# Token embedding, rotary attention and mixture-of-experts feed-forward for a batch

A Trainium2 kernel in raw Bass, and a series of changes to it. Each change is traced through the code, then its result is given.

All engines run one program of steps, which all but SP divide into 16 slots, and tables such as `FRONT` and `POST` give the slots of most stages of a batch. PE makes scores, transposes and products in PSUM; the Vector and Activation engines split operands into high and low parts, take maxima and exponentials and empty the banks; Pool gathers embeddings and sends token rows. The first six batches are routed: their rows go to `sorted_rows` in DRAM, and SP fetches blocks of 128 rows for the expert products, while the later batches run every expert and select by a mask. SP also assembles `stacks`, the operands of the scores, from `parts` by DMA. Every order between engines and transfers comes from counted semaphores.

## The inputs

The reference program's inputs, by name, type and shape:

~~~text
x: int32 [8, 256]
L0_tok_embeddings: float32 [8000, 256]
L0_attn_w_qkv: float32 [256, 768]
L0_attn_w_proj: float32 [256, 256]
L0_ffn_gate_w: float32 [8, 256]
L0_ffn_expert_w: float32 [8, 256, 256]
~~~

## The kernel

This version passes the check below. Parts that the changes do not touch are left out, as marked.

~~~python
from contextlib import ExitStack
import numpy as np
import concourse.bass as bass
from concourse import mybir
F32 = mybir.dt.float32
F32R = mybir.dt.float32r
I32 = mybir.dt.int32
U32 = mybir.dt.uint32
ALU = mybir.AluOpType
ACT = mybir.ActivationFunctionType
AX = mybir.AxisListType
P = 128
EPS = 1e-5
RING = 8
STRIP = 32
N_EXP = 8
STACKS = 3
VALS = 3
ROUTED = 6
BLOCKS = ROUTED * 2 + N_EXP - 1
PAIRS = (BLOCKS + 1) // 2
REGION = (ROUTED * 2 + 1) * P
NOWHERE = 1 << 30
# ... lines 24 to 39 left out
def tower(nc, x, emb, w_qkv, w_proj, gate_w, expert_w, rope, ramp, out):
    NB, N, _ = out.shape
    V, D = emb.shape
    HD = rope.shape[3]
    NH = D // HD
    NT = N // P
    C = D // P
    GROUPS = NH // 4
    SCALE = float(HD) ** -0.5
    KS = 3 * HD
    KM = KS + 2
    assert NT == 2 and C == 2 and NH == 16 and HD == 16 and NB % 2 == 0
    with ExitStack() as ctx:
        def sb(name, shape, dt=F32):
            return ctx.enter_context(nc.sbuf_tensor(name, shape, dt))
        def bank(name):
            return ctx.enter_context(nc.psum_tensor(name, [P, 512], F32))
        def sem(name):
            return ctx.enter_context(nc.semaphore(name))
# ... lines 59 to 85 left out
        ROW = 2 * D + 4
        with ExitStack() as late:
            def over(name, shape, dt=F32):
                return late.enter_context(nc.sbuf_tensor(name, shape, dt))
# ... lines 90 to 114 left out
        Q_LOW, Q_HIGH, K_HIGH, K_LOW = range(4)
        with nc.sbuf_tensor("ew_raw", [P, C, N_EXP * D], F32) as ew_raw:
# ... lines 117 to 158 left out
        sorted_rows = nc.dram_tensor("sorted_rows", [N_EXP * REGION, ROW], F32, kind="Internal").ap()
        def pair_of_banks(name):
            return ctx.enter_context(nc.psum_tensor(name, [P, 2, 512], F32))
# ... lines 162 to 183 left out
        t_ps, exp_ok, o_ps, o_ok = map(sem, "t_ps exp_ok o_ps o_ok".split())
        ot_ps, ors_ok, on_ok, ont_ps, oh_ok, ol_ok, proj_ps, h1_ok = map(
            sem, "ot_ps ors_ok on_ok ont_ps oh_ok ol_ok proj_ps h1_ok".split())
        g_stats, g_moments, g_var, g_rstd, g_normed, base_ok = map(
            sem, "g_stats g_moments g_var g_rstd g_normed base_ok".split())
        yt_ps, yh_ok, yl_ok, gate_ps, gate_ok, gatet_ps, score_ok, top_ok, at_ok, mask_ok = map(
            sem, "yt_ps yh_ok yl_ok gate_ps gate_ok gatet_ps score_ok top_ok at_ok mask_ok".split())
        exp_ps, acc_ok, res_ok, out_ok = map(sem, "expert_ps acc_ok res_ok out_ok".split())
        upper_ok, every_ok, blank_ok, row_ids_ok = map(sem, "upper_ok every_ok blank_ok row_ids_ok".split())
        place_ps, place_ok, placed_ok, ends_ok, row_no_ok, row_at_ok = map(
            sem, "place_ps place_ok placed_ok ends_ok row_no_ok row_at_ok".split())
        blank_at_ok, plan_ok, blanks_out, more_blanks_out = map(
            sem, "blank_at_ok plan_ok blanks_out more_blanks_out".split())
        rows_out = [sem("rows_out0"), sem("rows_out1")]
        block_in = [sem(f"block_in{i}") for i in range(3)]
        bt_ps, bh_ok, bl_ok, block_ps, block_ok = map(sem, "bt_ps bh_ok bl_ok block_ps block_ok".split())
        routed_out = [sem("routed_out0"), sem("routed_out1")]
        SLOTS = 16
        VISITS = 8
        UNITS = 8
        FRONT = dict(stats=-8, norm=-6, x=-5, x_low=-4, qk0=-3, qk1=-1, rotate0=-2, rotate1=0, t0=1, low0=2, t1=3, low1=4, v=5)
        EARLY = dict(stats=-8, norm=-6, x=-5, x_low=-4, qk0=-3, qk1=-2, rotate0=-2, rotate1=-1, t0=0, low0=1, t1=1, low1=2, v=3)
        SECOND = dict(stats=-13, norm=-13, x=-12, x_low=-11, qk0=-10, qk1=-9, rotate0=-9, rotate1=-8, t0=-6, low0=-5, t1=-5,
                      low1=-4, v=-3)
        POST = dict(o0=2, o1=4, norm0=3, norm1=5, on=6, o_low=7, proj=8, residual=9, stats=10, g_norm=11,
                    y=12, y_low=13, gate=14, gate_t=15, choose=15)
        QUICK = dict(POST, o_low=6, proj=7, residual=8, stats=8, g_norm=9, y=10, y_low=10, gate=11, gate_t=12, choose=12)
        LAST = dict(o0=2, o1=2, norm0=3, norm1=3, on=4, o_low=5, proj=6, residual=7, stats=7, g_norm=8,
                    y=9, y_low=10, gate=11, gate_t=12, choose=12)
        def early(k):
            return k < 4
        def front(k, what):
            table = SECOND if k == 1 else EARLY if early(k) else FRONT
            return SLOTS * (k - 2) + table[what]
        def post(k, what):
            return SLOTS * (k + 1) + (LAST if last(k) else QUICK if k == ROUTED - 1 else POST)[what]
        def batches(when, what, g):
            return [k for k in range(NB) if when(k, what) == g]
        def here(b, k):
            return 0 <= b + k < NB
        def steps(step):
            for b in range(-3, NB + 2):
                step(b, b % 2)
        def front_bank(k, t):
            return e_bank if early(k) and t == 1 else f_bank
        def first(b):
            return b == -2
        def second(b):
            return b == -1
        def score_pair(b, v):
            return t_pair if b == 0 and v % 2 else s_pair
        def maxima_slot(b):
            return 9 if b < 3 else 11
        def place(h):
            return 64 * (h % 2), h // 2
        def head(h):
            return 8 * (h % 2) + h // 2
        expert_banks = [e_bank, f_bank] + s_bank
        turn_bank = [f_bank, e_bank]
        def routed(b):
            return b < ROUTED
        def place_at(b):
            return SLOTS * (b + 1) + 13 if b == ROUTED - 1 else SLOTS * (b + 2) + 2
        TURNS = (5, 7, 9, 11, 13, 15, 16, 17, 18, 19, 20)
        def turn_at(m):
            return SLOTS * (NB - 1) + TURNS[m]
        def product_at(m):
            return turn_at(m + 1)
        PLAN = 17
        def blocks_of(m):
            return range(2 * m, min(2 * m + 2, BLOCKS))
        def fetches(m):
            return sum(16 * len(blocks_of(i)) for i in range(m % 3, m + 1, 3))
        def sent(m):
            return sum(16 * len(blocks_of(i)) for i in range(m % 2, m + 1, 2))
        def unit_in(b, s):
            slots = tuple(range(4, 12)) if b == NB else tuple(range(0, NH, 2))
            return slots.index(s) if s in slots else None
        def last(b):
            return b == NB - 1
        def tight(b):
            return b in (ROUTED - 1, NB - 1)
        def strips_bank(b, t):
            return t_bank[0] if last(b) and t == 1 else m_bank
        def wait(engine, semaphore, value):
            if value > 0:
                engine.wait_ge(semaphore, value)
        block = ctx.enter_context(nc.Block())
        @block.sync
        def _(sp):
# ... lines 274 to 277 left out
            sp.dma_start(rope_sb[:, :, :, :], rope).then_inc(rope_in, 16)
            sp.dma_start(tables[:, :], ramp).then_inc(rope_in, 16)
            sp.dma_start(gw_raw[:, :, :], gate_w).then_inc(gw_in, 16)
            for b in range(2):
                sp.wait_ge(gathered[b], 16 * NT)
            sp.dma_start(wp_raw, w_proj.rearrange("(c p) n -> p c n", p=P)).then_inc(wp_in, 16)
            def maximum(b, u):
                wait(sp, mt_ok, b * 2 + u + 1)
                for half in range(2):
                    r = 64 * half + KS
                    sp.dma_start(stacks[b % STACKS][r:r + 2, 4 * u:4 * u + 4, 0, :].bitcast(F32),
                                 max_rows[8 * half:8 * half + 8, u, :].bitcast(F32)).then_inc(m_in[u], 16)
            def restack(b):
                wait(sp, qkl_ok, b * NT + NT)
                wait(sp, t_ps, (b - STACKS) * NH + NH)
                for half in range(2):
                    r = 64 * half
                    both = stacks[b % STACKS][r:r + KS:3, :, :, :].bitcast(F32)
                    sp.dma_start(both.rearrange("d j k n -> d j (k n)"),
                                 parts[:, half, Q_HIGH:K_HIGH + 1, :].bitcast(F32)).then_inc(stack_in, 16)
                    for i, (q_part, k_part) in enumerate(((Q_LOW, K_HIGH), (Q_HIGH, K_LOW))):
                        for k, part in enumerate((q_part, k_part)):
                            sp.dma_start(stacks[b % STACKS][r + i + 1:r + KS:3, :, k, :].bitcast(F32),
                                         parts[:, half, part, :].bitcast(F32)).then_inc(stack_in, 16)
            def send_blanks():
                sp.wait_ge(blank_ok, 2)
                sp.wait_ge(blank_at_ok, 1)
                for e in range(N_EXP // 2, N_EXP):
                    row = sp.value_load(blank_at[0:1, e:e + 1], min_val=0, max_val=N_EXP * REGION - P)
                    sp.dma_start(sorted_rows[bass.ds(row, P), :], blank[:, :]).then_inc(more_blanks_out, 16)
            def fetch(m):
                if m == 0:
                    sp.wait_ge(plan_ok, PLAN)
                    sp.wait_ge(ew_l_ok, 8)
                    sp.wait_ge(blanks_out, 16 * N_EXP // 2)
                    sp.wait_ge(more_blanks_out, 16 * N_EXP // 2)
                    for i in range(2):
                        sp.wait_ge(rows_out[i], 16 * NT * ROUTED // 2)
                if m >= 3:
                    sp.wait_ge(routed_out[(m - 3) % 2], sent(m - 3))
                for j in blocks_of(m):
                    row = sp.value_load(block_row[0:1, j:j + 1], min_val=0, max_val=N_EXP * REGION - P)
                    sp.dma_start(fetched[m % 3][j % 2], sorted_rows[bass.ds(row, P), :]).then_inc(block_in[m % 3], 16)
            def store(b):
                wait(sp, res_ok, b - ROUTED + 2)
                sp.dma_start(out[b].rearrange("(t p) d -> p t d", p=P), res[:, :, :]).then_inc(out_ok, 16)
            def step(b, p):
                if b == NB - 2:
                    wait(sp, t_ps, b * NH)
                    sp.dma_start(ew_raw[:, :, :], expert_w).then_inc(ew_in, 16)
                if here(b, 0):
                    maximum(b, 1)
                if here(b, 2):
                    restack(b + 2)
                if here(b, 1):
                    maximum(b + 1, 0)
                if b == NB - 1:
                    for m in range(PAIRS):
                        fetch(m)
                if b == NB - 2:
                    send_blanks()
                if here(b, -2) and not routed(b - 2):
                    store(b - 2)
            sp.wait_ge(ones_ok, 1)
            def ones_rows(i):
                for half in range(2):
                    r = 64 * half + KS
                    sp.dma_start(stacks[i][r:r + 2, :, 1, :].bitcast(F32), ones[:, :]).then_inc(ones_in, 16)
            for i in range(STACKS):
                ones_rows(i)
            steps(step)
            sp.wait_ge(out_ok, 16 * (NB - ROUTED + 1))
            for m in (PAIRS - 2, PAIRS - 1):
                sp.wait_ge(routed_out[m % 2], sent(m))
        @block.gpsimd
        def _(pool):
# ... lines 354 to 363 left out
            def upper_triangle():
                pool.wait_ge(pool_filled, 3)
                g.affine_select(out=upper[:, :], in_=upper[:, :], compare_op=ALU.is_ge, fill=0.0, base=0,
                                pattern=[[1, P]], channel_multiplier=-1).then_inc(upper_ok, 1)
            def number_rows(b):
                wait(pool, rows_out[b % 2], 16 * NT * (b // 2))
                g.tensor_scalar(row_ids[b % 2], tab_ids[:, b * NT:(b + 1) * NT].rearrange("p (t o) -> p t o", o=1)
                                .broadcast_to([P, NT, ROW - 2 * D]), 0.0, None, ALU.add).then_inc(row_ids_ok, 1)
# ... lines 372 to 379 left out
            def make_blank():
                g.memset(blank[:, 0:2 * D], 0.0).then_inc(blank_ok, 1)
                g.memset(blank[:, 2 * D:ROW].bitcast(I32), NOWHERE).then_inc(blank_ok, 1)
            def send_blanks():
                pool.wait_ge(blank_ok, 2)
                pool.wait_ge(blank_at_ok, 1)
                for e in range(N_EXP // 2):
                    g.indirect_dma_start(sorted_rows, bass.IndirectOffsetOnAxis(ap=blank_at[:, e:e + 1], axis=0),
                                         blank[:, :], None, bounds_check=N_EXP * REGION - 1,
                                         oob_is_err=False).then_inc(blanks_out, 16)
            def send_results(m):
                wait(pool, block_ok, m + 1)
# ... lines 392 to 396 left out
            def gather(b):
                for j in range(b * NT, (b + 1) * NT):
                    pool.wait_ge(h_zero, b + 1)
                    g.indirect_dma_start(h0[:, j, :], None, emb, bass.IndirectOffsetOnAxis(ap=ids[:, j:j + 1], axis=0),
                                         bounds_check=V - 1, oob_is_err=False).then_inc(gathered[b], 16)
            def f_rs_of(b):
                wait(pool, f_moments, b * NT + NT)
                g.tensor_scalar(f_ve[:, :], f_mv[:, :, 1], EPS, None, ALU.add).then_inc(f_var, 1)
                wait(pool, f_var, b + 1)
                g.tensor_tensor(f_rs[:, :], f_ve[:, :], neg_half[:, :], ALU.pow).then_inc(f_rstd, 1)
# ... lines 407 to 412 left out
            def g_rs_of(b):
                wait(pool, g_moments, b * NT + NT)
                g.tensor_scalar(g_ve[:, :], g_mv[:, :, 1], EPS, None, ALU.add).then_inc(g_var, 1)
                wait(pool, g_var, b + 1)
                g.tensor_tensor(g_rs[:, :], g_ve[:, :], neg_half[:, :], ALU.pow).then_inc(g_rstd, 1)
            def residuals(b):
                wait(pool, g_normed, b * NT + NT)
                if b >= 2 and routed(b - 2):
                    wait(pool, rows_out[b % 2], 16 * NT * (b // 2))
                g.tensor_tensor(base[b % 2], h1[:, :, :], yn[b % 2], ALU.add).then_inc(base_ok, 1)
            def finish(b):
                wait(pool, acc_ok, (b - ROUTED) * 16 + 17)
                wait(pool, out_ok, (b - ROUTED) * 16 + 16)
                g.tensor_tensor(res[:, :, :], acc[:, 0, :, :], acc[:, 1, :, :], ALU.add).then_inc(res_ok, 1)
            def expert_weights(ks):
                for k in ks:
                    pool.wait_ge(ew_h_ok, k + 1)
                    w = slice(k % 4 * 2 * D, (k % 4 + 1) * 2 * D)
                    g.tensor_tensor(ew_l[:, k // 4, w], ew_raw[:, k // 4, w], ew_h[:, k // 4, w].bitcast(F32),
                                    ALU.subtract).then_inc(ew_l_ok, 1)
            def gate_weights():
                pool.wait_ge(gw_h_ok, 1)
                g.tensor_tensor(gw_parts[:, :, 1, :], gw_raw[:, :, :], gw_parts[:, :, 0, :].bitcast(F32),
                                ALU.subtract).then_inc(gw_l_ok, 1)
            def step(b, p):
                for s in range(SLOTS):
# ... lines 439 to 463 left out
                        gather(3)
                    if s == 6 and b in (-1, 0):
                        gather(2 * b + 6)
                        gather(2 * b + 7)
                    if s == 6 and b == -1:
                        gate_weights()
                    if b == NB - 2 and 6 <= s < 14:
                        expert_weights([s - 6])
                    if b == NB - 2 and s == 0:
                        make_blank()
                if b == NB + 1:
                    finish(b - 2)
            gather(0)
            gather(1)
            steps(step)
        @block.tensor
        def _(pe):
            mm = nc.tensor.matmul
            tr = nc.tensor.transpose
            def product(o, xh, xl, wh, wl):
                n = 0
                for c in range(C):
                    for a, w in ((xh, wh), (xl, wh), (xh, wl)):
                        m = mm(o, a(c), w(c), start=(n == 0), stop=(n == 3 * C - 1))
                        n += 1
                return m
# ... lines 490 to 514 left out
            def qk_transpose(b, t):
                if early(b):
                    wait(pe, roped, b * 2 * NT + 2 * t + 2)
                elif t == 0:
                    wait(pe, roped, b * 2 * NT + 2 * NT)
                else:
                    wait(pe, qkh_ok, b * NT + 1)
                    wait(pe, qkl_ok, b * NT + 1)
                wait(pe, rotated, b * NT + t + 1)
                for i in range(4):
                    m = tr(front_bank(b, t)[:, i * P:(i + 1) * P], qk[:, t, i, :, :].rearrange("p d j -> p (d j)"),
                           ident[:, :])
                m.then_inc(qkt_ps, 1)
            def scores_wait(b, v, half):
                if v == 0:
                    wait(pe, stack_in, b * 160 + 160)
                done = 2 * v - 2 if b == 0 else b * NH + 2 * v
                wait(pe, max_ok, done - half)
            def scores_tile(b, v, half, t):
                r, pair = place(2 * v + half)
                m = mm(score_pair(b, v)[:, half, t * N:(t + 1) * N], stacks[b % STACKS][r:r + KS, pair, 0, t * P:(t + 1) * P],
                       stacks[b % STACKS][r:r + KS, pair, 1, :], start=True, stop=True)
                if t == NT - 1:
                    m.then_inc(s_ps, 1)
            def max_transpose(b, u):
                wait(pe, o_ok, (b - 1) * GROUPS + (4 if u else 1 if maxima_slot(b) == 9 else 2))
                wait(pe, ml_ok, b * 2 + u + 1)
                for t in range(NT):
                    m = tr(o_bank[0:16, N + t * P:N + (t + 1) * P].bitcast(F32R),
                           max_parts[:, u, t, :, :, :].rearrange("p i a j -> p (i a j)"), ident_r[:, :])
                m.then_inc(mt_ps, 1)
            def t_scores_wait(b, v, half):
                if v == 0 and b == 0:
                    pe.wait_ge(ones_in, 96)
                    pe.wait_ge(wp_l_ok, 1)
                    pe.wait_ge(gw_l_ok, 1)
                    pe.wait_ge(max_ok, NH)
                if v % 4 == 0:
                    wait(pe, m_in[v // 4], b * 32 + 32)
                wait(pe, exp_ok, b * NH + 2 * v + half - 1)
            def t_scores_tile(b, v, half, c):
                r, pair = place(2 * v + half)
                m = mm(t_pair[:, half, c * N:(c + 1) * N], stacks[b % STACKS][r:r + KM, pair, 1, c * P:(c + 1) * P],
                       stacks[b % STACKS][r:r + KM, pair, 0, :], start=True, stop=True)
                if c == NT - 1:
                    m.then_inc(t_ps, 1)
            def visit(b, v):
                for half in range(2):
                    if here(b, 0):
                        t_scores_wait(b, v, half)
                    if here(b, 1):
                        scores_wait(b + 1, v, 1 - half)
                    for i in range(NT):
                        if here(b, 0):
                            t_scores_tile(b, v, half, i)
                        if here(b, 1):
                            scores_tile(b + 1, v, 1 - half, i)
            def outs_free(b, g):
                if g == 0:
                    wait(pe, mt_ok, b * 2 + 2)
                elif here(b, 1):
                    wait(pe, mt_ok, b * 2 + 3)
                else:
                    wait(pe, o_ok, b * GROUPS + g)
            def outputs(b, g):
                wait(pe, exp_ok, b * NH + 4 * g + 4)
                if g == 0 or g == 1 and maxima_slot(b + 1) == 9 or g == 2 and maxima_slot(b + 1) == 11:
                    outs_free(b, g)
# ... lines 583 to 634 left out
            def experts(b, p, n):
                banks, k = expert_banks, b - ROUTED
                u, t = n // NT, n % NT
                if k == 0 and n == 0:
                    wait(pe, block_ok, PAIRS)
                ahead = n - len(banks) + 1
                wait(pe, acc_ok, k * 16 + 2 * (ahead if k else max(ahead, 0)) + 1)
                product(banks[n % len(banks)][:, :], lambda c: y_h[p][:, c, t, :], lambda c: y_l[p][:, c, t, :],
                        lambda c: ew_h[:, c, 2 * u * D:2 * (u + 1) * D],
                        lambda c: ew_l[:, c, 2 * u * D:2 * (u + 1) * D]).then_inc(exp_ps, 1)
# ... lines 645 to 659 left out
            def turn_blocks(m):
                if m == 0:
                    pe.wait_ge(plan_ok, PLAN)
                for j in blocks_of(m):
                    columns[j] = pe.value_load(block_column[0:1, j:j + 1], min_val=0, max_val=(N_EXP - 1) * D)
                wait(pe, block_in[m % 3], fetches(m))
                wait(pe, bl_ok, m - 1)
                if m == 0:
                    wait(pe, v_ok, NB)
                if m == 1:
                    wait(pe, row_at_ok, ROUTED)
                for j in blocks_of(m):
                    for c in range(C):
                        k = (j % 2 * C + c) * P
                        i = tr(turn_bank[m % 2][:, k:k + P], fetched[m % 3][j % 2][:, c * P:(c + 1) * P], ident[:, :])
                i.then_inc(bt_ps, 1)
            def block_products(m):
                if m == 0:
                    pe.wait_ge(ew_l_ok, 8)
                    wait(pe, max_ok, NB * NH)
                wait(pe, bl_ok, m + 1)
                wait(pe, block_ok, m - 1)
                for j in blocks_of(m):
                    w = columns.pop(j)
                    i = product(s_bank[m % 2][:, j % 2 * D:(j % 2 + 1) * D],
                                lambda c: block_high[m % 2][:, (j % 2 * C + c) * P:(j % 2 * C + c + 1) * P],
                                lambda c: block_low[m % 2][:, (j % 2 * C + c) * P:(j % 2 * C + c + 1) * P],
                                lambda c: ew_h[:, c, bass.ds(w, D)], lambda c: ew_l[:, c, bass.ds(w, D)])
                i.then_inc(block_ps, 1)
            def step(b, p):
                for s in range(SLOTS):
# ... lines 691 to 719 left out
                    for k in batches(front, "v", g_at):
                        project_v(k)
                    if here(b, -1) and s == 1:
                        outputs(b - 1, 3)
                    if here(b, 0) and s in (5, 9, 13):
                        outputs(b, (s - 5) // 4)
                    for k in range(ROUTED):
                        if g_at == place_at(k):
                            count_places(k)
                    for m in range(PAIRS):
                        if g_at == turn_at(m):
                            turn_blocks(m)
                    for m in range(PAIRS):
                        if g_at == product_at(m):
                            block_products(m)
                    if here(b, -2) and not routed(b - 2) and unit_in(b, s) is not None:
                        experts(b - 2, p, unit_in(b, s))
                    for k in batches(post, "o0", g_at):
                        o_transpose(k, 0)
                        if last(k):
                            o_transpose(k, 1)
                    for k in batches(post, "proj", g_at):
                        if not last(k):
                            out_project(k)
            pe.wait_ge(ident_ok, 1)
# ... lines 745 to 748 left out
        def _(act):
            def copy(o, i):
                return nc.scalar.activation(o, i, ACT.Copy)
            def x_high(b):
                wait(act, xt_ps, b + 1)
                copy(x_h[:, :, :, :].rearrange("p c t n -> p (c t n)"), f_bank[:, :]).then_inc(xh_ok, 1)
            def values(b):
                wait(act, v_ps, b + 1)
                copy(vals[b % VALS][:, :, :, 0:HD], f_bank[:, :].rearrange("p (t h d) -> p t h d", t=NT, h=NH)).then_inc(v_ok, 1)
            def qk_high(b, t):
                wait(act, qkt_ps, b * NT + t + 1)
                wait(act, stack_in, b * 160)
                copy(parts[:, :, Q_HIGH:K_HIGH + 1, t * P:(t + 1) * P].rearrange("p i k n -> p k i n"),
                     front_bank(b, t)[:, :].rearrange("p (k i n) -> p k i n", k=2, i=2)).then_inc(qkh_ok, 1)
            def max_row(b, u):
                wait(act, mt_ps, b * 2 + u + 1)
                copy(max_rows[:, u, :], o_bank[0:16, N:2 * N]).then_inc(mt_ok, 1)
            def exp(b, v):
                if v % 2 == 0:
                    wait(act, o_ps, b * GROUPS + v // 2 - 1)
                for half in range(2):
                    wait(act, t_ps, b * NH + 2 * v + half + 1)
                    nc.scalar.activation(probs[:, (2 * v + half) % RING, :, :].rearrange("p c n -> p (c n)"), t_pair[:, half, :],
                                         ACT.Exp, scale=SCALE).then_inc(exp_ok, 1)
            def outputs(b, g):
                wait(act, o_ps, b * GROUPS + g + 1)
                if g == 0:
                    wait(act, ot_ps, b * NT)
                copy(o_t[:, g, :], o_bank[:, 0:N]).then_inc(o_ok, 1)
            def o_high(b):
                wait(act, ont_ps, b + 1)
                copy(o_h[:, :, :, :].rearrange("p c t n -> p (c t n)"), m_bank[:, :]).then_inc(oh_ok, 1)
            def y_high(b, p):
                wait(act, yt_ps, b + 1)
                copy(y_h[p][:, :, :, :].rearrange("p c t n -> p (c t n)"), m_bank[:, :]).then_inc(yh_ok, 1)
            def block_top(m):
                n = len(blocks_of(m)) * D
                wait(act, bt_ps, m + 1)
                wait(act, block_ps, m - 1)
                copy(block_high[m % 2][:, 0:n], turn_bank[m % 2][:, 0:n]).then_inc(bh_ok, 1)
            def gate_row(b):
                wait(act, gate_ps, b + 1)
                copy(gate_rows[:, :], m_bank[0:2 * N_EXP, 0:N]).then_inc(gate_ok, 1)
            def expert_weights(k):
                if k == 0:
                    act.wait_ge(ew_in, 16)
                w = slice(k % 4 * 2 * D, (k % 4 + 1) * 2 * D)
                copy(ew_h[:, k // 4, w], ew_raw[:, k // 4, w]).then_inc(ew_h_ok, 1)
            def step(b, p):
                for s in range(SLOTS):
# ... lines 799 to 814 left out
                    for k in batches(front, "v", g_at):
                        values(k)
                    if here(b, 1) and s == maxima_slot(b + 1):
                        max_row(b + 1, 0)
                    for k in batches(post, "y", g_at):
                        y_high(k, k % 2)
                    for k in batches(post, "gate", g_at):
                        gate_row(k)
                    for m in range(PAIRS):
                        if g_at == turn_at(m):
                            block_top(m)
                    if b == NB - 2 and 6 <= s < 14:
                        expert_weights(s - 6)
                    if first(b) and s == 4:
                        act.wait_ge(wp_in, 16)
                        copy(wp_h[:, :, :], wp_raw).then_inc(wp_h_ok, 1)
                        act.wait_ge(gw_in, 16)
                        copy(gw_parts[:, :, 0, :], gw_raw[:, :, :]).then_inc(gw_h_ok, 1)
            for c in range(C):
# ... lines 834 to 838 left out
        def _(dve):
# ... lines 840 to 846 left out
            def f_norm_a(b):
                dve.wait_ge(gathered[b], 16 * NT)
                norm_stats(b, lambda t: h0[:, b * NT + t, :], f_st, f_mv, f_stats, f_moments)
# ... lines 850 to 859 left out
            def rotate(b, t):
# ... lines 861 to 866 left out
                swap = front_bank(b, t)[:, :].rearrange("p (h i two) -> p h i two", two=2, i=HD // 2)[:, :, :, ::-1]
                sin = rope_sb[:, t, 1:2, :].broadcast_to([P, 2 * NH, HD]).rearrange("p h (i two) -> p h i two", two=2)
                v.tensor_tensor(rope_b[:, t, :, :].rearrange("p h (i two) -> p h i two", two=2), swap, sin,
                                ALU.mult).then_inc(roped, 1)
            def qk_low(b, t):
                wait(dve, qkh_ok, b * NT + t + 1)
                v.tensor_tensor(parts[:, :, Q_LOW:K_LOW + 1:K_LOW - Q_LOW, t * P:(t + 1) * P].rearrange("p i k n -> p k i n"),
                                front_bank(b, t)[:, :].rearrange("p (k i n) -> p k i n", k=2, i=2),
                                parts[:, :, Q_HIGH:K_HIGH + 1, t * P:(t + 1) * P].rearrange("p i k n -> p k i n").bitcast(F32),
                                ALU.subtract).then_inc(qkl_ok, 1)
            def maximum(b, k):
                for half in (1, 0):
                    wait(dve, s_ps, b * NH + 2 * k + 2 - half)
                    v.tensor_reduce(neg_max[:, k // 4, :, 4 * half + k % 4],
                                    score_pair(b, k)[:, half, :].rearrange("p (t n) -> p t n", t=NT), AX.X, ALU.max,
                                    negate=True).then_inc(max_ok, 1)
            def max_split(b, u):
                wait(dve, max_ok, b * NH + 8 * u + 8)
                whole = neg_max[:, u, :, :].rearrange("p t (i j) -> p t i j", i=2)
                v.tensor_copy(max_parts[:, u, :, :, 0, :], whole).then_inc(mh_ok, 1)
                wait(dve, mh_ok, b * 2 + u + 1)
                v.tensor_tensor(max_parts[:, u, :, :, 1, :], whole,
                                max_parts[:, u, :, :, 0, :].bitcast(F32), ALU.subtract).then_inc(ml_ok, 1)
            def o_norm(b, t):
                wait(dve, ot_ps, b * NT + t + 1)
                o = strips_bank(b, t)[:, :].rearrange("p (h s) -> p h s", s=STRIP)
                v.reciprocal(o_rs[:, t, :], o[:, :, HD]).then_inc(ors_ok, 1)
                wait(dve, ors_ok, b * NT + t + 1)
                v.tensor_tensor(o_n[:, t, :, :], o[:, :, 0:HD],
                                o_rs[:, t, :].rearrange("p (h o) -> p h o", o=1).broadcast_to([P, NH, HD]),
                                ALU.mult).then_inc(on_ok, 1)
            def o_low(b):
                wait(dve, oh_ok, b + 1)
                v.tensor_tensor(o_l[:, :, :, :].rearrange("p c t n -> p (c t n)"), m_bank[:, :],
                                o_h[:, :, :, :].rearrange("p c t n -> p (c t n)").bitcast(F32),
                                ALU.subtract).then_inc(ol_ok, 1)
            def residual(b):
                wait(dve, proj_ps, b + 1)
                wait(dve, base_ok, b)
                for t in range(NT):
                    v.tensor_tensor(h1[:, t, :], m_bank[:, t * D:(t + 1) * D], h0[:, b * NT + t, :],
                                    ALU.add).then_inc(h1_ok, 1)
            def g_norm_a(b):
                wait(dve, h1_ok, b * NT + NT)
                norm_stats(b, lambda t: h1[:, t, :], g_st, g_mv, g_stats, g_moments)
            def g_norm_b(b):
                wait(dve, g_rstd, b + 1)
                for t in range(NT):
                    if t == 0 and b >= 2 and routed(b - 2):
                        wait(dve, rows_out[b % 2], 16 * NT * (b // 2))
                    v.tensor_scalar(yn[b % 2][:, t, :], h1[:, t, :], g_mv[:, t, 0:1], g_rs[:, t:t + 1],
                                    ALU.subtract, ALU.mult).then_inc(g_normed, 1)
            def y_low(b, p):
                wait(dve, yh_ok, b + 1)
                v.tensor_tensor(y_l[p][:, :, :, :].rearrange("p c t n -> p (c t n)"), m_bank[:, :],
                                y_h[p][:, :, :, :].rearrange("p c t n -> p (c t n)").bitcast(F32),
                                ALU.subtract).then_inc(yl_ok, 1)
            def choose(b, p):
                wait(dve, gatet_ps, b + 1)
                both = m_bank[:, N:N + NT * 2 * N_EXP].rearrange("p (t a e) -> p t e a", t=NT, a=2)
                v.tensor_reduce(score[:, :, :], both, AX.X, ALU.add).then_inc(score_ok, 1)
                wait(dve, score_ok, b + 1)
                for t in range(NT):
                    v.max(top[:, t, :], score[:, t, :]).then_inc(top_ok, 1)
                for t in range(NT):
                    wait(dve, top_ok, b * NT + t + 1)
# ... lines 933 to 936 left out
            def find_rows(b):
# ... lines 938 to 947 left out
                wait(dve, placed_ok, b + 1)
                v.tensor_reduce(row_no[:, :], placed[:, :, :], AX.X, ALU.add).then_inc(row_no_ok, 1)
                wait(dve, row_no_ok, b + 1)
                v.tensor_copy(row_at[:, b, :], row_no[:, :]).then_inc(row_at_ok, 1)
            def plan_blocks():
                def per_block(a):
                    return a.rearrange("p (o e) -> p o e", o=1).broadcast_to([P, BLOCKS, N_EXP])
                def per_expert(a, n):
                    return a.rearrange("p (e o) -> p e o", o=1).broadcast_to([P, a.shape[1], n])
                block_no = per_expert(tab_block, N_EXP)
                wait(dve, ends_ok, ROUTED)
                v.tensor_scalar(blank_at[:, :], ends[ROUTED], tab_next, None, ALU.add).then_inc(blank_at_ok, 1)
                v.tensor_tensor(n_rows[:, :], ends[ROUTED], tab_start, ALU.subtract).then_inc(plan_ok, 1)
                dve.wait_ge(plan_ok, 1)
# ... lines 962 to 964 left out
                dve.wait_ge(plan_ok, 2)
                v.tensor_reduce(n_blocks[:, :], fuller[:, :, :], AX.X, ALU.add).then_inc(plan_ok, 1)
                dve.wait_ge(plan_ok, 3)
                v.tensor_tensor(lower[:, :, :], tab_lower.rearrange("p (a e) -> p a e", e=N_EXP),
                                n_blocks[:, :].rearrange("p (o e) -> p o e", o=1).broadcast_to([P, N_EXP, N_EXP]),
                                ALU.mult).then_inc(plan_ok, 1)
                dve.wait_ge(plan_ok, 4)
                v.tensor_reduce(block_end[:, :], lower[:, :, :], AX.X, ALU.add).then_inc(plan_ok, 1)
                dve.wait_ge(plan_ok, 5)
                v.tensor_tensor(block_start[:, :], block_end[:, :], n_blocks[:, :], ALU.subtract).then_inc(plan_ok, 1)
# ... lines 975 to 986 left out
                dve.wait_ge(plan_ok, 12)
                v.tensor_reduce(row_sum[:, :], owned_row[:, :, :], AX.X, ALU.add).then_inc(plan_ok, 1)
                dve.wait_ge(plan_ok, 14)
                v.tensor_scalar(block_row[:, :], row_sum[:, :], n_rows[:, 0:1], None, ALU.add).then_inc(plan_ok, 1)
                v.tensor_reduce(column_sum[:, :], owned_column[:, :, :], AX.X, ALU.add).then_inc(plan_ok, 1)
                dve.wait_ge(plan_ok, 16)
                v.tensor_copy(block_column[:, :], column_sum[:, :]).then_inc(plan_ok, 1)
            def block_rest(m):
                n = len(blocks_of(m)) * D
                wait(dve, bh_ok, m + 1)
                wait(dve, block_ps, m - 1)
                v.tensor_tensor(block_low[m % 2][:, 0:n], turn_bank[m % 2][:, 0:n], block_high[m % 2][:, 0:n].bitcast(F32),
                                ALU.subtract).then_inc(bl_ok, 1)
            def block_result(m):
                n = len(blocks_of(m))
                wait(dve, block_ps, m + 1)
                if m >= 2:
                    wait(dve, routed_out[m % 2], sent(m - 2))
                both = wide_raw[:, 2 * (m % 3) * ROW:2 * (m % 3 + 1) * ROW].rearrange("p (j r) -> p j r", j=2)
                v.tensor_tensor(result[m % 2][:, 0:n, :], s_bank[m % 2][:, 0:n * D].rearrange("p (j d) -> p j d", d=D),
                                both[:, 0:n, D:2 * D], ALU.add).then_inc(block_ok, 1)
            def select(b, p, n):
                banks, k = expert_banks, b - ROUTED
# ... lines 1010 to 1015 left out
                for j in range(2):
# ... lines 1017 to 1023 left out
                    v.scalar_tensor_tensor(out=acc[:, j, t, :], in0=y, scalar=mask[:, p, t, e:e + 1],
                                           in1=base[p][:, t, :] if u == 0 else acc[:, j, t, :],
                                           op0=ALU.mult, op1=ALU.add).then_inc(acc_ok, 1)
            def weights_low(w_l, raw, w_h, done):
                v.tensor_tensor(w_l, raw, w_h.bitcast(F32), ALU.subtract).then_inc(done, 1)
            def qkv_weights_low():
                for c in range(C):
                    dve.wait_ge(wqkv_h_ok, c + 1)
                    weights_low(wqkv_l[:, c, :], wqkv_raw[:, c, :], wqkv_h[:, c, :], wqkv_l_ok)
            def proj_weights_low():
                dve.wait_ge(wp_h_ok, 1)
                weights_low(wp_l[:, :, :], wp_raw, wp_h[:, :, :], wp_l_ok)
            def step(b, p):
                for s in range(SLOTS):
                    g_at = SLOTS * b + s
                    if here(b, 1) and s % 2:
                        maximum(b + 1, s // 2)
                        if s == 7:
                            max_split(b + 1, 0)
                    if here(b, 0) and s == 0:
                        max_split(b, 1)
                    for k in batches(post, "stats", g_at):
                        if not tight(k):
                            g_norm_a(k)
                    for k in batches(post, "g_norm", g_at):
                        g_norm_b(k)
                    if here(b, -2) and not routed(b - 2) and s > 0 and unit_in(b, s - 1) is not None:
                        select(b - 2, p, unit_in(b, s - 1))
                    for k in batches(front, "stats", g_at):
# ... lines 1053 to 1068 left out
                        for k in batches(post, f"norm{t}", g_at):
                            o_norm(k, t)
                    for k in batches(post, "o_low", g_at):
                        o_low(k)
                    for k in batches(post, "residual", g_at):
                        residual(k)
                        if tight(k):
                            g_norm_a(k)
                    for k in batches(post, "y_low", g_at):
                        y_low(k, k % 2)
                    for k in batches(post, "choose", g_at):
                        choose(k, k % 2)
                    for k in range(ROUTED):
                        if g_at == place_at(k):
                            find_rows(k)
                            if k == ROUTED - 1:
                                plan_blocks()
                    for m in range(PAIRS):
                        if g_at == turn_at(m):
                            block_rest(m)
                        if g_at == product_at(m):
                            block_result(m)
            dve.sem_inc(acc_ok, 1)
            for b in range(NB):
                v.memset(h0[:, b * NT:(b + 1) * NT, :], 0.0).then_inc(h_zero, 1)
            v.memset(ones[:, :], 1.0).then_inc(ones_ok, 1)
            dve.wait_ge(ident_ok, 1)
            v.tensor_copy(ident_r[:, :], ident[:, :]).then_inc(identr_ok, 1)
            for i in range(VALS):
                v.memset(vals[i][:, :, :, HD:STRIP], 0.0).then_inc(h_zero, 1)
            dve.wait_ge(h_zero, NB + VALS)
            for i in range(VALS):
                v.memset(vals[i][:, :, :, HD:HD + 1], 1.0).then_inc(filled, 1)
            steps(step)
def kernel(x, L0_tok_embeddings, L0_attn_w_qkv, L0_attn_w_proj, L0_ffn_gate_w, L0_ffn_expert_w):
    import concourse.bacc as bacc
    from concourse.bass_utils import run_bass_kernel_spmd
    def rows(a):
        a = a.reshape(-1, P, *a.shape[1:])
        return np.ascontiguousarray(a.swapaxes(0, 1))
# ... lines 1109 to 1120 left out
    args = [nc.dram_tensor(f"in_{n}", a.shape, mybir.dt.from_np(a.dtype), kind="ExternalInput").ap()
            for n, a in arrays.items()]
    out = nc.dram_tensor("out", (*x.shape, d), F32, kind="ExternalOutput").ap()
# ... lines 1124 to 1127 left out
~~~

## The check

Each version is built for the chip and then run in the instruction-level simulator with its race detector on. The run must end, and the outputs must be finite and agree with the reference within bounds. A version can fail by a data race (a PSUM bank conflict among them), a semaphore race, a deadlock, NaN or inf, wrong values, a read of memory that it has not written, or a refusal by the build. The simulator fills memory that was never written with NaN and refuses most reads of bytes that still belong to an earlier tile.

## Change 1, to the kernel above

~~~diff
--- before.py
+++ after.py
@@ -467,8 +467,8 @@
                         gather(2 * b + 7)
                     if s == 6 and b == -1:
                         gate_weights()
-                    if b == NB - 2 and 6 <= s < 14:
-                        expert_weights([s - 6])
+                    if b == NB - 2 and s >= 8:
+                        expert_weights([s - 8])
                     if b == NB - 2 and s == 0:
                         make_blank()
                 if b == NB + 1:
@@ -525,16 +525,15 @@
                     m = tr(front_bank(b, t)[:, i * P:(i + 1) * P], qk[:, t, i, :, :].rearrange("p d j -> p (d j)"),
                            ident[:, :])
                 m.then_inc(qkt_ps, 1)
-            def scores_wait(b, v, half):
+            def scores_wait(b, v):
                 if v == 0:
                     wait(pe, stack_in, b * 160 + 160)
-                done = 2 * v - 2 if b == 0 else b * NH + 2 * v
-                wait(pe, max_ok, done - half)
+                wait(pe, max_ok, v - 1 if b == 0 else b * VISITS + v)
             def scores_tile(b, v, half, t):
                 r, pair = place(2 * v + half)
                 m = mm(score_pair(b, v)[:, half, t * N:(t + 1) * N], stacks[b % STACKS][r:r + KS, pair, 0, t * P:(t + 1) * P],
                        stacks[b % STACKS][r:r + KS, pair, 1, :], start=True, stop=True)
-                if t == NT - 1:
+                if half == 0 and t == NT - 1:
                     m.then_inc(s_ps, 1)
             def max_transpose(b, u):
                 wait(pe, o_ok, (b - 1) * GROUPS + (4 if u else 1 if maxima_slot(b) == 9 else 2))
@@ -548,7 +547,7 @@
                     pe.wait_ge(ones_in, 96)
                     pe.wait_ge(wp_l_ok, 1)
                     pe.wait_ge(gw_l_ok, 1)
-                    pe.wait_ge(max_ok, NH)
+                    pe.wait_ge(max_ok, VISITS)
                 if v % 4 == 0:
                     wait(pe, m_in[v // 4], b * 32 + 32)
                 wait(pe, exp_ok, b * NH + 2 * v + half - 1)
@@ -562,8 +561,8 @@
                 for half in range(2):
                     if here(b, 0):
                         t_scores_wait(b, v, half)
-                    if here(b, 1):
-                        scores_wait(b + 1, v, 1 - half)
+                    if here(b, 1) and half == 0:
+                        scores_wait(b + 1, v)
                     for i in range(NT):
                         if here(b, 0):
                             t_scores_tile(b, v, half, i)
@@ -676,7 +675,7 @@
             def block_products(m):
                 if m == 0:
                     pe.wait_ge(ew_l_ok, 8)
-                    wait(pe, max_ok, NB * NH)
+                    wait(pe, max_ok, NB * VISITS)
                 wait(pe, bl_ok, m + 1)
                 wait(pe, block_ok, m - 1)
                 for j in blocks_of(m):
@@ -875,13 +874,12 @@
                                 parts[:, :, Q_HIGH:K_HIGH + 1, t * P:(t + 1) * P].rearrange("p i k n -> p k i n").bitcast(F32),
                                 ALU.subtract).then_inc(qkl_ok, 1)
             def maximum(b, k):
-                for half in (1, 0):
-                    wait(dve, s_ps, b * NH + 2 * k + 2 - half)
-                    v.tensor_reduce(neg_max[:, k // 4, :, 4 * half + k % 4],
-                                    score_pair(b, k)[:, half, :].rearrange("p (t n) -> p t n", t=NT), AX.X, ALU.max,
-                                    negate=True).then_inc(max_ok, 1)
+                wait(dve, s_ps, b * VISITS + k + 1)
+                v.tensor_reduce(neg_max[:, k // 4, :, :].rearrange("p t (i j) -> p i t j", i=2)[:, :, :, k % 4],
+                                score_pair(b, k)[:, :, :].rearrange("p i (t n) -> p i t n", t=NT), AX.X, ALU.max,
+                                negate=True).then_inc(max_ok, 1)
             def max_split(b, u):
-                wait(dve, max_ok, b * NH + 8 * u + 8)
+                wait(dve, max_ok, b * VISITS + 4 * u + 4)
                 whole = neg_max[:, u, :, :].rearrange("p t (i j) -> p t i j", i=2)
                 v.tensor_copy(max_parts[:, u, :, :, 0, :], whole).then_inc(mh_ok, 1)
                 wait(dve, mh_ok, b * 2 + u + 1)
~~~

The change replaces the two per-half reductions in `maximum` with one per visit, rescales the `s_ps` and `max_ok` counts to match, and starts Pool's `expert_weights` two slots later. Two things are to be checked: whether the single `s_ps` increment follows all the score tiles of its visit, and whether each rescaled `max_ok` wait still keeps PE from overwriting scores that `maximum` has yet to read.

`visit` takes `half` 0 then 1 and passes `1 - half` to `scores_tile`, so the tiles are issued as half 1 with t 0 and 1, then half 0 with t 0 and 1. The increment sits at `if half == 0 and t == NT - 1`, the fourth tile. Matmuls complete in program order, as the Trainium skill says under "TensorE: Matmul & The Clock Gate", so one `s_ps` count covers all four tiles, and `maximum` waits for `b * VISITS + k + 1`.

In batch 0 odd visits use `t_pair` and even ones `s_pair`. Visit v overwrites visit v - 2, and `v - 1` counts cover reductions 0 to v - 2. Later batches use only `s_pair`, and `b * VISITS + v` covers visit v - 1. Transposed scores enter `t_pair` after 8 counts, `max_split` takes four visits per `u`, and `block_products` awaits the total. Each reduction needs only tiles PE has already issued.

Pool's eight chunks now fill slots 8 to 15. `fetch` and `block_products` still await `ew_l_ok` at 8.

Verdict: it passes the check.

Result: the version passed the check.

## Change 2, to the kernel above

This one passes the check and is taken as given; a later change starts from it.

~~~diff
--- before.py
+++ after.py
@@ -308,7 +308,6 @@
             def fetch(m):
                 if m == 0:
                     sp.wait_ge(plan_ok, PLAN)
-                    sp.wait_ge(ew_l_ok, 8)
                     sp.wait_ge(blanks_out, 16 * N_EXP // 2)
                     sp.wait_ge(more_blanks_out, 16 * N_EXP // 2)
                     for i in range(2):
@@ -823,8 +822,8 @@
                     for m in range(PAIRS):
                         if g_at == turn_at(m):
                             block_top(m)
-                    if b == NB - 2 and 6 <= s < 14:
-                        expert_weights(s - 6)
+                    if b == NB - 2 and s >= 8:
+                        expert_weights(s - 8)
                     if first(b) and s == 4:
                         act.wait_ge(wp_in, 16)
                         copy(wp_h[:, :, :], wp_raw).then_inc(wp_h_ok, 1)
~~~

## Change 3, on top of change 2

~~~diff
--- before.py
+++ after.py
@@ -192,8 +192,7 @@
         upper_ok, every_ok, blank_ok, row_ids_ok = map(sem, "upper_ok every_ok blank_ok row_ids_ok".split())
         place_ps, place_ok, placed_ok, ends_ok, row_no_ok, row_at_ok = map(
             sem, "place_ps place_ok placed_ok ends_ok row_no_ok row_at_ok".split())
-        blank_at_ok, plan_ok, blanks_out, more_blanks_out = map(
-            sem, "blank_at_ok plan_ok blanks_out more_blanks_out".split())
+        blank_at_ok, plan_ok, blanks_out = map(sem, "blank_at_ok plan_ok blanks_out".split())
         rows_out = [sem("rows_out0"), sem("rows_out1")]
         block_in = [sem(f"block_in{i}") for i in range(3)]
         bt_ps, bh_ok, bl_ok, block_ps, block_ok = map(sem, "bt_ps bh_ok bl_ok block_ps block_ok".split())
@@ -304,12 +303,11 @@
                 sp.wait_ge(blank_at_ok, 1)
                 for e in range(N_EXP // 2, N_EXP):
                     row = sp.value_load(blank_at[0:1, e:e + 1], min_val=0, max_val=N_EXP * REGION - P)
-                    sp.dma_start(sorted_rows[bass.ds(row, P), :], blank[:, :]).then_inc(more_blanks_out, 16)
+                    sp.dma_start(sorted_rows[bass.ds(row, P), :], blank[:, :]).then_inc(blanks_out, 16)
             def fetch(m):
                 if m == 0:
                     sp.wait_ge(plan_ok, PLAN)
-                    sp.wait_ge(blanks_out, 16 * N_EXP // 2)
-                    sp.wait_ge(more_blanks_out, 16 * N_EXP // 2)
+                    sp.wait_ge(blanks_out, 16 * N_EXP)
                     for i in range(2):
                         sp.wait_ge(rows_out[i], 16 * NT * ROUTED // 2)
                 if m >= 3:
@@ -466,8 +464,8 @@
                         gather(2 * b + 7)
                     if s == 6 and b == -1:
                         gate_weights()
-                    if b == NB - 2 and 6 <= s < 14:
-                        expert_weights([s - 6])
+                    if b == NB - 2 and s >= 8:
+                        expert_weights([s - 8])
                     if b == NB - 2 and s == 0:
                         make_blank()
                 if b == NB + 1:
@@ -544,10 +542,12 @@
                 m.then_inc(mt_ps, 1)
             def t_scores_wait(b, v, half):
                 if v == 0 and b == 0:
-                    pe.wait_ge(ones_in, 96)
+                    pe.wait_ge(ones_in, 64)
                     pe.wait_ge(wp_l_ok, 1)
                     pe.wait_ge(gw_l_ok, 1)
                     pe.wait_ge(max_ok, NH)
+                if v == 0 and b == 2:
+                    pe.wait_ge(ones_in, 96)
                 if v % 4 == 0:
                     wait(pe, m_in[v // 4], b * 32 + 32)
                 wait(pe, exp_ok, b * NH + 2 * v + half - 1)
~~~

The change counts all blank-row transfers on `blanks_out`, starts Pool's `expert_weights` two slots later, and splits PE's `ones_in` wait into 64 at batch 0 and 96 at batch 2. Two things are to be checked: whether `ones_in` at 64 proves that the rows read by batches 0 and 1 have landed, and whether the waits in `fetch` order blank rows and `ew_raw` reads before its transfers.

`ones_rows` issues two transfers for each of `stacks[0]`, `stacks[1]` and `stacks[2]`, and each adds 16 to `ones_in`, 96 in all. SP issues the six without a wait between them. Transfers on one HWDGE queue need not complete in issue order, because each one's increments come from engines that finish independently. A count of 64 can come from the four transfers of the first two stacks, or from those of `stacks[1]` and `stacks[2]` with `stacks[0]` outstanding. The wait before batch 0's transposed scores, which read the ones rows through `r:r + KM`, does not identify its transfers. This is a semaphore race. The wait for 96 at batch 2 is a full count but comes later.

In `fetch`, 128 on `blanks_out` is the whole sum of Pool's four transfers and SP's four. Pool's subtractions increment only `ew_l_ok`, which `fetch` does not await, and chunks 5 and 6 now stand in slots 13 and 14. That leaves `ew_raw` open, a second fault. `fetch` runs in step `NB - 1`, whereas PE meets its `ones_in` wait in step 0.

Verdict: it fails with a semaphore race.

Result: the version failed with a semaphore race.

~~~text
SemaphoreRace: PE (I-1088) waits for semaphore $145 ones_in >= 64, which can be met by SP (I-63) (incremented it to 16), SP (I-64) (incremented it to 32), SP (I-65) (incremented it to 48), SP (I-66) (incremented it to 64) and also by SP (I-65) (incremented it to 48), SP (I-66) (incremented it to 64), SP (I-67) (incremented it to 80), SP (I-68) (incremented it to 96): on hardware the wait may pass after either.
~~~

## Change 4, on top of change 1

~~~diff
--- before.py
+++ after.py
@@ -467,8 +467,8 @@
                         gather(2 * b + 7)
                     if s == 6 and b == -1:
                         gate_weights()
-                    if b == NB - 2 and s >= 8:
-                        expert_weights([s - 8])
+                    if b == NB - 2 and 6 <= s < 14:
+                        expert_weights([s - 6])
                     if b == NB - 2 and s == 0:
                         make_blank()
                 if b == NB + 1:
~~~

The change moves Pool's `expert_weights` calls back to slots 6 to 13, the slots in which the Activation engine makes its own. Two things are to be checked: whether Pool's waits on `ew_h_ok` in those slots hold back no work that the Activation engine needs first, and whether each wait covers the chunk of `ew_h` that Pool then reads.

In slot s of step `NB - 2` Pool subtracts chunk s - 6 after `ew_h_ok` reaches s - 5, and the Activation engine copies chunk s - 6 in the same slot s. Pool therefore asks only for Activation work up to its own slot. With this diff the programs of Pool, SP and the Activation engine are call for call those of the kernel above, which is given as passing, so a circle would need a new wait on PE or the Vector engine. There, PE's `b * VISITS + v` asks for the reduction of visit v - 1. That reduction is one Vector instruction in the place of two adjacent ones, and it asks only for tiles PE issued in visit v - 1. Neither wait reaches later Pool work.

The Activation engine copies chunks 0 to 7 in order through a strict FIFO, each adding one to `ew_h_ok`. Count k + 1 therefore proves that copies 0 to k have finished. Pool then reads `ew_h[:, k // 4, w]` with the same `w` the copy wrote. The eight copies meet the largest wait, 8, and `fetch` still awaits `ew_l_ok` at 8 before it writes over `ew_raw`.

Verdict: it passes the check.

Result: the version passed the check.

## Change 5, on top of change 1

~~~diff
--- before.py
+++ after.py
@@ -192,8 +192,7 @@
         upper_ok, every_ok, blank_ok, row_ids_ok = map(sem, "upper_ok every_ok blank_ok row_ids_ok".split())
         place_ps, place_ok, placed_ok, ends_ok, row_no_ok, row_at_ok = map(
             sem, "place_ps place_ok placed_ok ends_ok row_no_ok row_at_ok".split())
-        blank_at_ok, plan_ok, blanks_out, more_blanks_out = map(
-            sem, "blank_at_ok plan_ok blanks_out more_blanks_out".split())
+        blank_at_ok, plan_ok, blanks_out = map(sem, "blank_at_ok plan_ok blanks_out".split())
         rows_out = [sem("rows_out0"), sem("rows_out1")]
         block_in = [sem(f"block_in{i}") for i in range(3)]
         bt_ps, bh_ok, bl_ok, block_ps, block_ok = map(sem, "bt_ps bh_ok bl_ok block_ps block_ok".split())
@@ -304,13 +303,11 @@
                 sp.wait_ge(blank_at_ok, 1)
                 for e in range(N_EXP // 2, N_EXP):
                     row = sp.value_load(blank_at[0:1, e:e + 1], min_val=0, max_val=N_EXP * REGION - P)
-                    sp.dma_start(sorted_rows[bass.ds(row, P), :], blank[:, :]).then_inc(more_blanks_out, 16)
+                    sp.dma_start(sorted_rows[bass.ds(row, P), :], blank[:, :]).then_inc(blanks_out, 16)
             def fetch(m):
                 if m == 0:
                     sp.wait_ge(plan_ok, PLAN)
-                    sp.wait_ge(ew_l_ok, 8)
-                    sp.wait_ge(blanks_out, 16 * N_EXP // 2)
-                    sp.wait_ge(more_blanks_out, 16 * N_EXP // 2)
+                    sp.wait_ge(blanks_out, 16 * N_EXP)
                     for i in range(2):
                         sp.wait_ge(rows_out[i], 16 * NT * ROUTED // 2)
                 if m >= 3:
@@ -544,10 +541,12 @@
                 m.then_inc(mt_ps, 1)
             def t_scores_wait(b, v, half):
                 if v == 0 and b == 0:
-                    pe.wait_ge(ones_in, 96)
+                    pe.wait_ge(ones_in, 64)
                     pe.wait_ge(wp_l_ok, 1)
                     pe.wait_ge(gw_l_ok, 1)
                     pe.wait_ge(max_ok, VISITS)
+                if v == 0 and b == 2:
+                    pe.wait_ge(ones_in, 96)
                 if v % 4 == 0:
                     wait(pe, m_in[v // 4], b * 32 + 32)
                 wait(pe, exp_ok, b * NH + 2 * v + half - 1)
@@ -822,8 +821,8 @@
                     for m in range(PAIRS):
                         if g_at == turn_at(m):
                             block_top(m)
-                    if b == NB - 2 and 6 <= s < 14:
-                        expert_weights(s - 6)
+                    if b == NB - 2 and s >= 8:
+                        expert_weights(s - 8)
                     if first(b) and s == 4:
                         act.wait_ge(wp_in, 16)
                         copy(wp_h[:, :, :], wp_raw).then_inc(wp_h_ok, 1)
~~~

The change merges `more_blanks_out` into `blanks_out`, drops the `ew_l_ok` wait in `fetch`, splits PE's `ones_in` wait, and delays the Activation engine's `expert_weights`. Two things are to be checked: whether the waits left in `fetch` order blank rows and Pool's `ew_raw` reads before its transfers, and whether `ones_in` at 64 proves that the rows read by batches 0 and 1 have landed.

In `fetch`, `blanks_out` at `16 * N_EXP` = 128 is the sum of four transfers from Pool and four from SP, each adding 16. Only all eight together reach it. Pool's subtractions read `ew_raw` and increment only `ew_l_ok`. The waits left in `fetch` count Vector work on `plan_ok` and transfers on `blanks_out`, `rows_out` and, for `m >= 3`, `routed_out`. With chunks 5 and 6 in Pool's slots 13 and 14, the bytes that `fetched` shares with `ew_raw` are left open to a race.

`ones_rows` issues six transfers in a row, two per stack, each adding 16 to `ones_in`. They need not complete in issue order: each is split over DMA engines that finish independently. A count of 64 can be the four transfers of `stacks[0]` and `stacks[1]`, or the four of `stacks[1]` and `stacks[2]`. PE's wait before batch 0's transposed scores therefore does not say which rows landed, and it is a semaphore race.

PE meets this wait in step 0; `fetch` first runs in step `NB - 1`. The `ones_in` fault comes first.

Verdict: it fails with a semaphore race.

Result: the version failed with a semaphore race.

~~~text
SemaphoreRace: PE (I-1081) waits for semaphore $145 ones_in >= 64, which can be met by SP (I-63) (incremented it to 16), SP (I-64) (incremented it to 32), SP (I-65) (incremented it to 48), SP (I-66) (incremented it to 64) and also by SP (I-65) (incremented it to 48), SP (I-66) (incremented it to 64), SP (I-67) (incremented it to 80), SP (I-68) (incremented it to 96): on hardware the wait may pass after either.
~~~

## Change 6, on top of change 4

~~~diff
--- before.py
+++ after.py
@@ -544,7 +544,7 @@
                 m.then_inc(mt_ps, 1)
             def t_scores_wait(b, v, half):
                 if v == 0 and b == 0:
-                    pe.wait_ge(ones_in, 96)
+                    pe.wait_ge(ones_in, 64)
                     pe.wait_ge(wp_l_ok, 1)
                     pe.wait_ge(gw_l_ok, 1)
                     pe.wait_ge(max_ok, VISITS)
~~~

The change lowers PE's only wait on `ones_in`, made before the first transposed scores, from 96 to 64. Two things are to be checked: whether `ones_in` at 64 proves that the ones rows of `stacks[0]` and `stacks[1]` have landed while those of `stacks[2]` may be in flight, and whether the ones rows of `stacks[2]` are ordered before their first read.

SP's loop `for i in range(STACKS)` calls `ones_rows` three times. Each call issues two transfers that add 16 to `ones_in`, so six transfers are in flight together and end at 96. Their completion is not FIFO. The value 64 can be reached by the two pairs for `stacks[0]` and `stacks[1]`, or by the pairs for `stacks[1]` and `stacks[2]` while a row of `stacks[0]` is outstanding. The wait for 64 before batch 0 cannot tell these apart, and the check counts that as a semaphore race.

The ones rows of `stacks[2]` are first read by batch 2, and no `ones_in` wait now asks for their counts. On a chip the rows would still be there. The ten `restack(0)` transfers follow on SP's queue, each over 16 engines, and the Trainium skill, in "DMA: Bandwidth & Descriptors", says that a semaphore increment lands after every earlier write of its engine; PE has already awaited `stack_in` at 160. The fault is one of the check's rule: the wait does not name its transfers.

Verdict: it fails with a semaphore race.

Result: the version failed with a semaphore race.

~~~text
SemaphoreRace: PE (I-1083) waits for semaphore $145 ones_in >= 64, which can be met by SP (I-63) (incremented it to 16), SP (I-64) (incremented it to 32), SP (I-65) (incremented it to 48), SP (I-66) (incremented it to 64) and also by SP (I-65) (incremented it to 48), SP (I-66) (incremented it to 64), SP (I-67) (incremented it to 80), SP (I-68) (incremented it to 96): on hardware the wait may pass after either.
~~~

## Change 7, to the kernel above

~~~diff
--- before.py
+++ after.py
@@ -261,8 +261,6 @@
             return slots.index(s) if s in slots else None
         def last(b):
             return b == NB - 1
-        def tight(b):
-            return b in (ROUTED - 1, NB - 1)
         def strips_bank(b, t):
             return t_bank[0] if last(b) and t == 1 else m_bank
         def wait(engine, semaphore, value):
@@ -281,6 +279,7 @@
             for b in range(2):
                 sp.wait_ge(gathered[b], 16 * NT)
             sp.dma_start(wp_raw, w_proj.rearrange("(c p) n -> p c n", p=P)).then_inc(wp_in, 16)
+            sp.dma_start(ew_raw[:, :, :], expert_w).then_inc(ew_in, 16)
             def maximum(b, u):
                 wait(sp, mt_ok, b * 2 + u + 1)
                 for half in range(2):
@@ -292,7 +291,7 @@
                 wait(sp, t_ps, (b - STACKS) * NH + NH)
                 for half in range(2):
                     r = 64 * half
-                    both = stacks[b % STACKS][r:r + KS:3, :, :, :].bitcast(F32)
+                    both = stacks[b % STACKS][r:r + HD, :, :, :].bitcast(F32)
                     sp.dma_start(both.rearrange("d j k n -> d j (k n)"),
                                  parts[:, half, Q_HIGH:K_HIGH + 1, :].bitcast(F32)).then_inc(stack_in, 16)
                     for i, (q_part, k_part) in enumerate(((Q_LOW, K_HIGH), (Q_HIGH, K_LOW))):
@@ -334,8 +333,6 @@
                 if b == NB - 1:
                     for m in range(PAIRS):
                         fetch(m)
-                if b == NB - 2:
-                    send_blanks()
                 if here(b, -2) and not routed(b - 2):
                     store(b - 2)
             sp.wait_ge(ones_ok, 1)
@@ -343,7 +340,7 @@
                 for half in range(2):
                     r = 64 * half + KS
                     sp.dma_start(stacks[i][r:r + 2, :, 1, :].bitcast(F32), ones[:, :]).then_inc(ones_in, 16)
-            for i in range(STACKS):
+            for i in range(2):
                 ones_rows(i)
             steps(step)
             sp.wait_ge(out_ok, 16 * (NB - ROUTED + 1))
@@ -680,7 +677,7 @@
                 wait(pe, bl_ok, m + 1)
                 wait(pe, block_ok, m - 1)
                 for j in blocks_of(m):
-                    w = columns.pop(j)
+                    w = pe.value_load(block_column[0:1, j:j + 1], min_val=0, max_val=(N_EXP - 1) * D)
                     i = product(s_bank[m % 2][:, j % 2 * D:(j % 2 + 1) * D],
                                 lambda c: block_high[m % 2][:, (j % 2 * C + c) * P:(j % 2 * C + c + 1) * P],
                                 lambda c: block_low[m % 2][:, (j % 2 * C + c) * P:(j % 2 * C + c + 1) * P],
@@ -729,8 +726,7 @@
                     for m in range(PAIRS):
                         if g_at == turn_at(m):
                             turn_blocks(m)
-                    for m in range(PAIRS):
-                        if g_at == product_at(m):
+                        if g_at == turn_at(m) + 1:
                             block_products(m)
                     if here(b, -2) and not routed(b - 2) and unit_in(b, s) is not None:
                         experts(b - 2, p, unit_in(b, s))
@@ -823,8 +819,8 @@
                     for m in range(PAIRS):
                         if g_at == turn_at(m):
                             block_top(m)
-                    if b == NB - 2 and 6 <= s < 14:
-                        expert_weights(s - 6)
+                    if second(b) and s % 2:
+                        expert_weights(s // 2)
                     if first(b) and s == 4:
                         act.wait_ge(wp_in, 16)
                         copy(wp_h[:, :, :], wp_raw).then_inc(wp_h_ok, 1)
@@ -1043,7 +1039,7 @@
                     if here(b, 0) and s == 0:
                         max_split(b, 1)
                     for k in batches(post, "stats", g_at):
-                        if not tight(k):
+                        if not last(k):
                             g_norm_a(k)
                     for k in batches(post, "g_norm", g_at):
                         g_norm_b(k)
@@ -1072,7 +1068,7 @@
                         o_low(k)
                     for k in batches(post, "residual", g_at):
                         residual(k)
-                        if tight(k):
+                        if last(k):
                             g_norm_a(k)
                     for k in batches(post, "y_low", g_at):
                         y_low(k, k % 2)
@@ -1086,7 +1082,7 @@
                     for m in range(PAIRS):
                         if g_at == turn_at(m):
                             block_rest(m)
-                        if g_at == product_at(m):
+                        if g_at == turn_at(m) + 1:
                             block_result(m)
             dve.sem_inc(acc_ok, 1)
             for b in range(NB):
~~~

The change adds an early `ew_raw` load, edits `restack`'s row slice, drops SP's `send_blanks` call and one `ones_rows` call, and reschedules expert weights, block products and norm statistics. Two things are to be checked: whether `restack`'s transfers write every row of `stacks` that the scores read, without overlapping, and whether every count awaited on `ones_in` and `more_blanks_out` is reached.

`restack` works with `HD` = 16 and `KS` = 48. Its first transfer now writes rows r to r + 15, both planes of `stacks`. The next, for `Q_LOW`, writes `r + i + 1:r + KS:3` with i = 0, which is rows r + 1, r + 4 and on to r + 46 of plane 0. Rows r + 1, r + 4, r + 7, r + 10 and r + 13 belong to both. SP issues the two back to back after one wait on `qkl_ok`, with none on `stack_in` between them. DMAs on one queue are not ordered in their writes, so either may land last in those rows of `stacks[0]`. This is a data race. Rows r + 18, r + 21 and on to r + 45 are left unwritten by these transfers, although the scores read all 48.

`range(2)` issues four `ones_rows` transfers, so `ones_in` ends at 64 and PE's wait for 96 never passes. SP no longer calls `send_blanks`, so `more_blanks_out` stays at 0 while `fetch` awaits 64.

Those two stalls come later: `restack(0)` runs in step -2, PE's wait stands in step 0 and `fetch` in step `NB - 1`.

Verdict: it fails with a data race.

Result: the version failed with a data race.

~~~text
RaceCondition: Single-core race (core 0)
WRITE(stacks0) without proper synchronization with prior op WRITE(stacks0) that updates stack_in to 16, but this WRITE only waited on stack_in >= 0. Both are SDMA packets (numbered per (queue, engine) ring, over the whole run, in the order their producers registered them): prior is packets on HWDGE queue of SP (qSPDynamicHW) engines 0,1,2,3,4,5,6,7,8,9,10,11,12,13,14,15 (#12 on engine 0); current is packets on HWDGE queue of SP (qSPDynamicHW) engines 0,1,2,3,4,5,6,7,8,9,10,11,12,13,14,15 (#13 on engine 0): the two DMAs spray these bytes over their engines differently (or the simulator does not [cut]
[cut]
~~~
